# Layer-0 expert mixing split between VectorE and GpSimd, with the output-bias add moved to ScalarE and GpSimd

A Trainium2 kernel in raw Bass, reviewed for correctness before it was run.

## The reference

~~~python
import numpy as np
import jax
import jax.numpy as jnp
def _softmax(x, axis=-1):
    return jax.nn.softmax(x, axis=axis)
def _gelu(x):
    return jax.nn.gelu(x, approximate=True)
def _silu(x):
    return jax.nn.silu(x)
def _sigmoid(x):
    return jax.nn.sigmoid(x)
def _layernorm(x, axis=-1, eps=1e-05):
    m = jnp.mean(x, axis=axis, keepdims=True)
    v = jnp.var(x, axis=axis, keepdims=True)
    return (x - m) / jnp.sqrt(v + eps)
def _scatter_add(tgt, idx, src, axis=0):
    return tgt.at[idx].add(src)
def _segment_sum(src, seg, n):
    return jax.ops.segment_sum(src, seg, n)
kernel_name = 'mk_adj_ffn_d2_adj_r2_12b235'
def setup_inputs(seed: int=0):
    np.random.seed(seed)
    _w = jnp.asarray
    def _rec_inputs():
        import jax
        import jax.numpy as jnp
        _gk = jax.random.key(seed)
        x = -0.0005207 + 1.001 * jax.random.normal(jax.random.fold_in(_gk, 1), (2048, 128), jnp.float32)
        _w = (1.0 + jnp.arange(2048, dtype=jnp.float32)) ** (-0.5)
        _w = _w / _w.mean()
        _pij = jnp.clip(0.000976562 * _w[:, None] * _w[None, :], 0.0, 1.0)
        _a = jax.random.uniform(jax.random.fold_in(_gk, 2), (2048, 2048)) < _pij
        adj = _a.astype(jnp.int32)
        return (x, adj)
    x, adj = _rec_inputs()
    def _L0_gnn_setup():
        import math
        import jax, jax.numpy as jnp
        import numpy as np
        N = 4096
        F_IN = 128
        F_OUT = 128
        key = jax.random.key(seed)
        ks = jax.random.split(key, 9)
        s = 1.0 / math.sqrt(F_IN)
        return {'x': jax.random.normal(ks[0], (N, F_IN), dtype=jnp.float32), 'adj': jax.random.randint(ks[1], (N, N), 0, 2, dtype=jnp.int32), 'Wq': jax.random.uniform(ks[2], (F_OUT, F_IN), jnp.float32, -s, s), 'bq': jax.random.uniform(ks[3], (F_OUT,), jnp.float32, -s, s), 'Wk': jax.random.uniform(ks[4], (F_OUT, F_IN), jnp.float32, -s, s), 'bk': jax.random.uniform(ks[5], (F_OUT,), jnp.float32, -s, s), 'Wv': jax.random.uniform(ks[6], (F_OUT, F_IN), jnp.float32, -s, s), 'bv': jax.random.uniform(ks[7], (F_OUT,), jnp.float32, -s, s)}
    _L0_gnn_all = _L0_gnn_setup()
    _L0_gnn_in = {k: v for k, v in _L0_gnn_all.items() if k in ('Wq', 'bq', 'Wk', 'bk', 'Wv', 'bv')}
    del _L0_gnn_all
    def _L0_ffn_setup():
        import jax, jax.numpy as jnp
        import numpy as np
        NUM_EXPERTS = 8
        TOP_K = 2
        B, S, D = (8, 4096, 128)
        def _moe(tokens, router_w, w1, b1, w2, b2):
            N = tokens.shape[0]
            E = router_w.shape[0]
            logits = tokens.astype(jnp.float32) @ router_w.astype(jnp.float32).T
            probs = jax.nn.softmax(logits, axis=-1)
            rw, re = jax.lax.top_k(probs, TOP_K)
            if TOP_K > 1:
                rw = rw / jnp.maximum(rw.sum(-1, keepdims=True), 1e-12)
            rw = rw.astype(tokens.dtype)
            combine = jnp.zeros((N, E), tokens.dtype).at[jnp.arange(N)[:, None], re].set(rw)
            out = tokens
            for e in range(E):
                h = jax.nn.gelu(tokens @ w1[e] + b1[e], approximate=False)
                y = h @ w2[e] + b2[e]
                out = out + combine[:, e:e + 1] * y
            return out
        key = jax.random.key(seed)
        ks = jax.random.split(key, 4)
        scale = 1.0 / np.sqrt(D).astype(np.float32)
        return {'input_embeddings': jax.random.normal(ks[0], (B, S, D), jnp.float32), 'router_w': jax.random.normal(ks[1], (NUM_EXPERTS, D), jnp.float32) * scale, 'w1': jax.random.normal(ks[2], (NUM_EXPERTS, D, D), jnp.float32) * scale, 'b1': jnp.zeros((NUM_EXPERTS, D), jnp.float32), 'w2': jax.random.normal(ks[3], (NUM_EXPERTS, D, D), jnp.float32) * scale, 'b2': jnp.zeros((NUM_EXPERTS, D), jnp.float32)}
    _L0_ffn_all = _L0_ffn_setup()
    _L0_ffn_in = {k: v for k, v in _L0_ffn_all.items() if k in ('router_w', 'w1', 'b1', 'w2', 'b2')}
    del _L0_ffn_all
    def _L1_gnn_setup():
        import jax, jax.numpy as jnp
        import numpy as np
        ALPHA = 0.2
        NEG_FILL = -9000000000000000.0
        key = jax.random.key(seed)
        k_h, k_adj, k_W, k_a = jax.random.split(key, 4)
        N, D_IN, D_OUT = (4096, 128, 128)
        h = jax.random.normal(k_h, (N, D_IN), dtype=jnp.float32)
        adj = jax.random.randint(k_adj, (N, N), 0, 2, dtype=jnp.int32)
        W = jax.random.normal(k_W, (D_IN, D_OUT), dtype=jnp.float32) * (1.414 * np.sqrt(2.0 / (D_IN + D_OUT)))
        a = jax.random.normal(k_a, (2 * D_OUT, 1), dtype=jnp.float32) * (1.414 * np.sqrt(2.0 / (2 * D_OUT + 1)))
        return {'h': h, 'adj': adj, 'W': W, 'a': a}
    _L1_gnn_all = _L1_gnn_setup()
    _L1_gnn_in = {k: v for k, v in _L1_gnn_all.items() if k in ('W', 'a')}
    del _L1_gnn_all
    def _L1_ffn_setup():
        import jax, jax.numpy as jnp
        import numpy as np
        D_MODEL = 128
        EXPERT_DIM = 256
        NUM_EXPERTS = 8
        TOP_K = 2
        SEQ_LEN = 1024
        BATCH = 2
        key = jax.random.key(seed)
        ks = jax.random.split(key, 8)
        s = 0.02
        x = jax.random.normal(ks[0], (SEQ_LEN, BATCH, D_MODEL), dtype=jnp.float32)
        Wg = jax.random.normal(ks[1], (D_MODEL, NUM_EXPERTS), dtype=jnp.float32) * s
        bg = jax.random.normal(ks[2], (NUM_EXPERTS,), dtype=jnp.float32) * s
        bias = jnp.zeros((NUM_EXPERTS,), dtype=jnp.float32)
        W1 = jax.random.normal(ks[3], (NUM_EXPERTS, D_MODEL, EXPERT_DIM), dtype=jnp.float32) * s
        b1 = jax.random.normal(ks[4], (NUM_EXPERTS, EXPERT_DIM), dtype=jnp.float32) * s
        W2 = jax.random.normal(ks[5], (NUM_EXPERTS, EXPERT_DIM, D_MODEL), dtype=jnp.float32) * s
        b2 = jax.random.normal(ks[6], (NUM_EXPERTS, D_MODEL), dtype=jnp.float32) * s
        return {'x': x, 'Wg': Wg, 'bg': bg, 'bias': bias, 'W1': W1, 'b1': b1, 'W2': W2, 'b2': b2}
    _L1_ffn_all = _L1_ffn_setup()
    _L1_ffn_in = {k: v for k, v in _L1_ffn_all.items() if k in ('Wg', 'bg', 'bias', 'W1', 'b1', 'W2', 'b2')}
    del _L1_ffn_all
    return {'x': x, 'adj': adj, 'L0_gnn_Wq': _L0_gnn_in['Wq'], 'L0_gnn_bq': _L0_gnn_in['bq'], 'L0_gnn_Wk': _L0_gnn_in['Wk'], 'L0_gnn_bk': _L0_gnn_in['bk'], 'L0_gnn_Wv': _L0_gnn_in['Wv'], 'L0_gnn_bv': _L0_gnn_in['bv'], 'L0_ffn_router_w': _L0_ffn_in['router_w'], 'L0_ffn_w1': _L0_ffn_in['w1'], 'L0_ffn_b1': _L0_ffn_in['b1'], 'L0_ffn_w2': _L0_ffn_in['w2'], 'L0_ffn_b2': _L0_ffn_in['b2'], 'L1_gnn_W': _L1_gnn_in['W'], 'L1_gnn_a': _L1_gnn_in['a'], 'L1_ffn_Wg': _L1_ffn_in['Wg'], 'L1_ffn_bg': _L1_ffn_in['bg'], 'L1_ffn_bias': _L1_ffn_in['bias'], 'L1_ffn_W1': _L1_ffn_in['W1'], 'L1_ffn_b1': _L1_ffn_in['b1'], 'L1_ffn_W2': _L1_ffn_in['W2'], 'L1_ffn_b2': _L1_ffn_in['b2']}
def reference(x, adj, L0_gnn_Wq, L0_gnn_bq, L0_gnn_Wk, L0_gnn_bk, L0_gnn_Wv, L0_gnn_bv, L0_ffn_router_w, L0_ffn_w1, L0_ffn_b1, L0_ffn_w2, L0_ffn_b2, L1_gnn_W, L1_gnn_a, L1_ffn_Wg, L1_ffn_bg, L1_ffn_bias, L1_ffn_W1, L1_ffn_b1, L1_ffn_W2, L1_ffn_b2):
    import jax
    import jax.numpy as jnp
    def _L0_gnn_ref(x, adj, Wq, bq, Wk, bk, Wv, bv):
        import math
        import jax, jax.numpy as jnp
        import numpy as np
        N = 4096
        F_IN = 128
        F_OUT = 128
        q = x @ Wq.T + bq
        k = x @ Wk.T + bk
        v = x @ Wv.T + bv
        d = q.shape[-1]
        scores = q @ k.T / jnp.sqrt(jnp.asarray(d, q.dtype))
        neg = jnp.asarray(-9000000000000000.0, scores.dtype)
        scores = jnp.where(adj > 0, scores, neg)
        attention = jax.nn.softmax(scores, axis=-1)
        att = attention @ v
        return jax.nn.elu(att)
    def _L0_ffn_ref(input_embeddings, router_w, w1, b1, w2, b2):
        import jax, jax.numpy as jnp
        import numpy as np
        NUM_EXPERTS = 8
        TOP_K = 2
        B, S, D = (8, 4096, 128)
        def _moe(tokens, router_w, w1, b1, w2, b2):
            N = tokens.shape[0]
            E = router_w.shape[0]
            logits = tokens.astype(jnp.float32) @ router_w.astype(jnp.float32).T
            probs = jax.nn.softmax(logits, axis=-1)
            rw, re = jax.lax.top_k(probs, TOP_K)
            if TOP_K > 1:
                rw = rw / jnp.maximum(rw.sum(-1, keepdims=True), 1e-12)
            rw = rw.astype(tokens.dtype)
            combine = jnp.zeros((N, E), tokens.dtype).at[jnp.arange(N)[:, None], re].set(rw)
            out = tokens
            for e in range(E):
                h = jax.nn.gelu(tokens @ w1[e] + b1[e], approximate=False)
                y = h @ w2[e] + b2[e]
                out = out + combine[:, e:e + 1] * y
            return out
        b, s, d = input_embeddings.shape
        tokens = input_embeddings.reshape(b * s, d)
        return _moe(tokens, router_w, w1, b1, w2, b2).reshape(b, s, d)
    def _L1_gnn_ref(h, adj, W, a):
        import jax, jax.numpy as jnp
        import numpy as np
        ALPHA = 0.2
        NEG_FILL = -9000000000000000.0
        d_out = W.shape[1]
        Wh = h @ W
        Wh1 = Wh @ a[:d_out]
        Wh2 = Wh @ a[d_out:]
        e = Wh1 + Wh2.T
        e = jnp.where(e > 0, e, ALPHA * e)
        scores = jnp.where(adj > 0, e, NEG_FILL)
        attention = jax.nn.softmax(scores, axis=1)
        h_prime = attention @ Wh
        return jax.nn.elu(h_prime)
    def _L1_ffn_ref(x, Wg, bg, bias, W1, b1, W2, b2):
        import jax, jax.numpy as jnp
        import numpy as np
        D_MODEL = 128
        EXPERT_DIM = 256
        NUM_EXPERTS = 8
        TOP_K = 2
        SEQ_LEN = 1024
        BATCH = 2
        x_flat = x.reshape(-1, D_MODEL)
        gate_logits = x_flat @ Wg + bg + bias
        topk_vals, topk_idx = jax.lax.top_k(gate_logits, TOP_K)
        topk_w = jax.nn.softmax(topk_vals, axis=-1)
        combine = (jax.nn.one_hot(topk_idx, NUM_EXPERTS, dtype=x.dtype) * topk_w[..., None]).sum(axis=1)
        h = jax.nn.relu(jnp.einsum('td,edh->teh', x_flat, W1) + b1)
        y = jnp.einsum('teh,ehd->ted', h, W2) + b2
        out = jnp.einsum('ted,te->td', y, combine)
        return out.reshape(x.shape)
    x = x + _L0_gnn_ref(_layernorm(x, axis=-1), adj, L0_gnn_Wq, L0_gnn_bq, L0_gnn_Wk, L0_gnn_bk, L0_gnn_Wv, L0_gnn_bv)
    x = x + _L0_ffn_ref(_layernorm(x, axis=-1)[None], L0_ffn_router_w, L0_ffn_w1, L0_ffn_b1, L0_ffn_w2, L0_ffn_b2)[0]
    x = x + _L1_gnn_ref(_layernorm(x, axis=-1), adj, L1_gnn_W, L1_gnn_a)
    x = x + _L1_ffn_ref(_layernorm(x, axis=-1)[None], L1_ffn_Wg, L1_ffn_bg, L1_ffn_bias, L1_ffn_W1, L1_ffn_b1, L1_ffn_W2, L1_ffn_b2)[0]
    return x
_drawn_inputs = setup_inputs
def setup_inputs(seed=0):
    import zlib
    import numpy as np
    out = dict(_drawn_inputs(seed))
    spreads = {'L0_ffn_b1': (0.0, 0.322), 'L0_ffn_b2': (0.0, 0.1), 'L1_ffn_bias': (0.0, 0.8)}
    factors = {'L0_gnn_bq': 7.058,
     'L0_gnn_bk': 8.0,
     'L1_ffn_Wg': 3.79,
     'L1_ffn_bg': 8.0,
     'L1_ffn_W1': 4.303,
     'L1_ffn_b1': 8.0,
     'L1_ffn_W2': 3.564,
     'L1_ffn_b2': 8.0}
    for name, (base, spread) in spreads.items():
        noise = np.random.default_rng([zlib.crc32(name.encode()), seed]).standard_normal(out[name].shape)
        drawn = base * np.exp(spread * noise) if base else spread * noise
        out[name] = jnp.asarray(drawn.astype(out[name].dtype))
    for name, factor in factors.items():
        out[name] = (out[name] * factor).astype(out[name].dtype)
    return out
~~~

## The kernel before

This version passed the check below.

Parts that the change does not touch are left out, as marked.

~~~python
import concourse.bass as bass
from concourse import mybir
from contextlib import ExitStack
P = 128
N = 2048
D = 128
TILES = N // P
GROUP = 4
GROUPS = TILES // GROUP
PAIR = 2
GW = GROUP * P
CHUNKS = N // GW
EXPERTS = 8
WSCALE = 64.0
MASKED = -9.0e15
SLOPE = 0.2
EPS = 1e-5
H_RING = 8
H16_RING = 8
def two_layer_graph_moe(nc, a, out):
    f32, f16, bf16, i32 = mybir.dt.float32, mybir.dt.float16, mybir.dt.bfloat16, mybir.dt.int32
    ALU, ACT, AX = mybir.AluOpType, mybir.ActivationFunctionType, mybir.AxisListType
    ctx = ExitStack()
    with ctx:
        def sb(name, shape, dt=f32):
            return ctx.enter_context(nc.sbuf_tensor(name, shape, dt))
        def sem(name):
            return ctx.enter_context(nc.semaphore(name))
        x = sb("x", [P, TILES, D])
        xT = sb("xT", [P, GROUPS, 2, GW], f16)
        slotA = sb("slotA", [P, 2, N], i32)
        adj_slot = slotA
        bent = slotA[:, :, :].bitcast(f32)
        slotB = sb("slotB", [P, 2, N])
        qk = slotB[:, :, :].bitcast(f16)
        qT = [qk[:, 0, 0:N], qk[:, 0, N:2 * N]]
        kT = [qk[:, 1, 0:N], qk[:, 1, N:2 * N]]
        mask_slot = sb("mask_slot", [P, 2, N], bf16)
        mask_all = sb("mask_all", [P, TILES, N], bf16)
        z = sb("z", [P, 2, N])
        pT = sb("pT", [P, 2, TILES, PAIR * P])
        pT16 = pT[:, :, :, :].bitcast(f16).rearrange("p w t (s n) -> p w t s n", s=2)
        v = sb("v", [P, TILES, D])
        v16 = v[:, :, :].bitcast(f16).rearrange("p t (s d) -> p t s d", s=2)
# ... lines 45 to 66 left out
        LATE_TILES = 8
# ... lines 68 to 96 left out
        bank = [ctx.enter_context(nc.psum_tensor(f"bank{i}", [P, GW], f32)) for i in range(8)]
        def tiles_of(b):
            return bank[b][:, :].rearrange("p (u d) -> p u d", d=D)
        consts_made = sem("consts_made")
# ... lines 101 to 113 left out
        def held(who, eng, *waits):
            for s, n in waits:
                need(eng, s, n)
            if any(not isinstance(n, int) for _, n in waits):
                eng.sem_inc(resumed[who], 1)
        class NormChain:
# ... lines 120 to 137 left out
        def norm_stats(dve, ch, i, g, *ready):
# ... lines 139 to 143 left out
            for u in range(GROUP):
                dve.bn_aggr(ch.mv[:, u, :], ch.stats[:, u, :]).then_inc(ch.aggregated, 1)
        def norm_rstd(gp, ch, i):
            held("gp", gp, (ch.aggregated, GROUP * i + GROUP), (ch.rstd_done, i))
            gp.tensor_scalar(ch.var[:, :], ch.mv[:, :, 1], EPS, None, ALU.add).then_inc(ch.var_done, 1)
            held("gp", gp, (ch.var_done, i + 1), (ch.centred, GROUP * i))
            gp.tensor_tensor(ch.rstd[:, :], ch.var[:, :], minus_half[:, :], ALU.pow).then_inc(ch.rstd_done, 1)
        def norm_centre_dve(dve, ch, i, g):
            held("dve", dve, (ch.rstd_done, i + 1), (ch.turned, i))
            for u in range(GROUP):
                dve.tensor_scalar(ch.xn[:, u, :], x[:, GROUP * g + u, :], ch.mv[:, u, 0:1],
                                  ch.rstd[:, u:u + 1], ALU.subtract, ALU.mult).then_inc(ch.centred, 1)
        def norm_turn(pe, ch, i, b, *bank_free):
            held("pe", pe, (ch.centred, GROUP * i + GROUP), *bank_free)
# ... lines 158 to 160 left out
        def norm_hi(act, ch, i, g, b):
            held("act", act, (ch.turned, i + 1))
            act.activation(xT[:, g, 0, :], bank[b][:, :], ACT.Copy).then_inc(ch.hi_done, 1)
        def norm_lo(dve, ch, i, g, b):
            held("dve", dve, (ch.hi_done, i + 1))
# ... lines 166 to 175 left out
        QSCALE = float(D) ** -0.5
        QKV_BANKS = ((0, 1, 2), (3, 6, 7))
        def tiles_in(g):
            return range(GROUP * g, GROUP * g + GROUP)
        def first_stats_dve(dve, g):
            dve.wait_ge(x_loaded[g], 16)
            for n in tiles_in(g):
                dve.bn_stats(first["stats"][:, n, :], x[:, n, :]).then_inc(post.stats_done, 1)
            dve.wait_ge(post.stats_done, GROUP * (g + 1))
            for n in tiles_in(g):
                dve.bn_aggr(first["mv"][:, n, :], first["stats"][:, n, :]).then_inc(post.aggregated, 1)
        def first_rstd_gp(gp, g):
            mine = slice(GROUP * g, GROUP * (g + 1))
            gp.wait_ge(post.aggregated, GROUP * (g + 1))
            gp.tensor_scalar(first["var"][:, mine], first["mv"][:, mine, 1], EPS, None, ALU.add)\
              .then_inc(post.var_done, 1)
            gp.wait_ge(post.var_done, g + 1)
            gp.tensor_tensor(first["rstd"][:, mine], first["var"][:, mine], minus_half[:, :], ALU.pow)\
              .then_inc(post.rstd_done, 1)
        def first_centre_dve(dve, g):
            dve.wait_ge(post.rstd_done, g + 1)
            if g >= 2:
                dve.wait_ge(post.turned, g - 1)
            for n in tiles_in(g):
                dve.tensor_scalar(first_xn[g % 2][:, n % GROUP, :], x[:, n, :], first["mv"][:, n, 0:1],
                                  first["rstd"][:, n:n + 1], ALU.subtract, ALU.mult).then_inc(post.centred, 1)
        def first_turn_pe(pe, g):
            pe.wait_ge(post.centred, GROUP * (g + 1))
            if g >= 2:
                pe.wait_ge(post.lo_done, g - 1)
            for u in range(GROUP):
                mm = pe.transpose(bank[4 + g % 2][:, u * P:(u + 1) * P], first_xn[g % 2][:, u, :], ident[:, :])
            mm.then_inc(post.turned, 1)
        def first_hi_act(act, g):
            act.wait_ge(post.turned, g + 1)
            act.activation(xT[:, g, 0, :], bank[4 + g % 2][:, :], ACT.Copy).then_inc(post.hi_done, 1)
        def first_lo_dve(dve, g):
            dve.wait_ge(post.hi_done, g + 1)
            dve.tensor_tensor(xT[:, g, 1, :], bank[4 + g % 2][:, :], xT[:, g, 0, :], ALU.subtract)\
               .then_inc(post.lo_done, 1)
        def qkv_pe(pe, g):
            pe.wait_ge(post.lo_done, g + 1)
            banks = QKV_BANKS[g % 2]
            for w, done, read in ((0, q_ready, q_float), (1, k_ready, k_float)):
# ... lines 220 to 231 left out
        def qkv_act(act, g):
# ... lines 233 to 239 left out
            act.wait_ge(q_float, g + 1)
            act.activation(qT[0][:, mine], qf[0][:, mine], ACT.Copy).then_inc(q_hi, 1)
            act.wait_ge(k_float, g + 1)
            act.activation(kT[0][:, mine], qf[1][:, mine], ACT.Copy).then_inc(k_hi, 1)
        def v_dve(dve, g):
            dve.wait_ge(v_ready, g + 1)
            dve.scalar_tensor_tensor(vf[:, GROUP * g:GROUP * (g + 1), :], tiles_of(QKV_BANKS[g % 2][2]), 1.0 / WSCALE,
                                     bvb[:, :].unsqueeze(1).broadcast_to([P, GROUP, D]),
                                     ALU.mult, ALU.add).then_inc(v_done, 1)
        def v_hi_act(act, g):
            mine = slice(GROUP * g, GROUP * (g + 1))
            act.wait_ge(v_done, g + 1)
            act.activation(v16[:, mine, 0, :], vf[:, mine, :], ACT.Copy).then_inc(v_hi, 1)
        def v_lo_gp(gp, g):
            mine = slice(GROUP * g, GROUP * (g + 1))
            gp.wait_ge(v_hi, g + 1)
            gp.tensor_tensor(v16[:, mine, 1, :], vf[:, mine, :], v16[:, mine, 0, :], ALU.subtract).then_inc(v_lo, 1)
        def qk_lo_gp(gp, g):
            mine = slice(g * GW, (g + 1) * GW)
            gp.wait_ge(q_hi, g + 1)
            gp.tensor_tensor(qT[1][:, mine], qf[0][:, mine], qT[0][:, mine], ALU.subtract).then_inc(q_lo, 1)
            gp.wait_ge(k_hi, g + 1)
            gp.tensor_tensor(kT[1][:, mine], qf[1][:, mine], kT[0][:, mine], ALU.subtract).then_inc(k_lo, 1)
        AHEAD_MASK = (1, 2)
        class Attention:
# ... lines 265 to 271 left out
        STEPS = TILES // 2
        QUARTERS = TILES // 4
# ... lines 274 to 305 left out
        GP_COLS, DVE_COLS = slice(0, N // 2), slice(N // 2, N)
# ... lines 307 to 323 left out
        def masked_max0(dve, A, g, u):
# ... lines 325 to 327 left out
            for c in range(CHUNKS):
                held("dve", dve, (A.s["scores_ready"], CHUNKS * n + c + 1))
                dve.tensor_tensor_reduce(z[:, w, c * GW:(c + 1) * GW], bank[c][:, :],
                                         mask_slot[:, w, c * GW:(c + 1) * GW], 1.0, -3.0e38,
                                         ALU.add, ALU.max, mx4[:, w, c:c + 1]).then_inc(A.s["masked"], 1)
            held("dve", dve, (A.s["masked"], CHUNKS * (n + 1)))
            dve.tensor_reduce(neg_max[:, w:w + 1], mx4[:, w, :], AX.X, ALU.max, negate=True)\
               .then_inc(A.s["max_negated"], 1)
        FRONT = (GROUPS - 1) * GW
        HEAD = AHEAD_MASK[1]
# ... lines 338 to 347 left out
        def leaky_dve(dve, A, g, u):
            n = GROUP * g + u
            held("dve", dve, (A.s["masked"], n - 1))
            dve.scalar_tensor_tensor(bent[:, u % 2, FRONT:N], bcast_b02[:, :], neg_a[:, bass.ts(n, 1)],
                                     bcast_b[:, FRONT:N], ALU.add, ALU.max).then_inc(A.s["back_done"], 1)
        def head_dve(dve, A):
            for u in range(HEAD):
                dve.wait_ge(A.s["front_done"], u + 1)
                dve.wait_ge(slot_sem(A, "mask_loaded", u), 16)
                dve.tensor_tensor_reduce(z_of(A, u)[:, 0:FRONT], bent[:, u, 0:FRONT], mask_slot[:, u, 0:FRONT], 1.0,
                                         -3.0e38, ALU.add, ALU.max, mx4[:, u, 0:1]).then_inc(head_masked, 1)
            dve.wait_ge(b_done, GROUPS)
            dve.wait_ge(b02_done, 1)
            for u in range(HEAD):
                leaky_dve(dve, A, 0, u)
                dve.wait_ge(A.s["back_done"], u + 1)
                dve.tensor_tensor_reduce(z_of(A, u)[:, FRONT:N], bent[:, u, FRONT:N], mask_slot[:, u, FRONT:N], 1.0,
                                         -3.0e38, ALU.add, ALU.max, mx4[:, u, 1:2]).then_inc(A.s["masked"], 1)
                dve.wait_ge(head_masked, u + 1)
                dve.wait_ge(A.s["masked"], u + 1)
# ... lines 368 to 370 left out
        def masked_max1(dve, A, g, u):
# ... lines 372 to 375 left out
            dve.tensor_tensor_reduce(z_of(A, u), bent[:, w, :], mask_slot[:, w, :], 1.0, -3.0e38,
                                     ALU.add, ALU.max, mx4[:, w, 0:1]).then_inc(A.s["masked"], 1)
            held("dve", dve, (A.s["masked"], n + 1))
            dve.tensor_scalar(neg_max[:, u:u + 1], mx4[:, w, 0:1], -1.0, None, ALU.mult)\
# ... lines 380 to 385 left out
        SPILLS = ("dve", "act", "dve", "act")
# ... lines 387 to 394 left out
        def spill(eng, who, A, g, u, quarters=range(QUARTERS)):
            n, pair = GROUP * g + u, 2 * g + u // 2
            for q in quarters:
# ... lines 398 to 408 left out
                if A is at[0]:
                    eng.activation(pT16[:, u // 2, keys, 0, rows], src, ACT.Copy).then_inc(A.s["spilled_hi"], 1)
                    continue
                dst = pT[:, u // 2, keys, rows]
                if who == "act":
                    eng.activation(dst, src, ACT.Copy).then_inc(A.s[f"spilled{q % 2}"], 1)
                else:
                    eng.tensor_copy(dst, src).then_inc(A.s[f"spilled{q % 2}"], 1)
        def invert_dve(dve, A, g, u):
            n, pair = GROUP * g + u, 2 * g + u // 2
            held("dve", dve, (A.s["exp_done"], n + 1), (A.s["normed"], PAIR * (pair - 1)))
            dve.reciprocal(rinv[:, u:u + 1], rowsum[:, u:u + 1]).then_inc(A.s["inverted"], 1)
        def values_pe(pe, A, pair, w, part, parts):
            if part == 0:
                held("pe", pe, (A.s["spilled0"], 2 * PAIR * (pair + 1)), (A.s["spilled1"], 2 * PAIR * (pair + 1)))
# ... lines 424 to 446 left out
        def elu_start_dve(dve, A, pair, w):
# ... lines 448 to 453 left out
            held("dve", dve, (A.s["normed"], PAIR * (pair + 1)))
            dve.tensor_scalar(att_neg[:, mine, :], att[:, mine, :], 0.0, None, ALU.min).then_inc(A.s["neg_done"], 1)
            dve.scalar_tensor_tensor(pair_x(pair), att[:, mine, :], 0.0, pair_x(pair), ALU.max, ALU.add)\
               .then_inc(A.s["added"], 1)
        def elu_act(act, A, pair, w):
            held("act", act, (A.s["neg_done"], pair + 1))
            mine = slice(PAIR * w, PAIR * w + PAIR)
            act.activation(att_neg[:, mine, :], att_neg[:, mine, :], ACT.Exp).then_inc(A.s["neg_exp"], 1)
        def elu_end_dve(dve, A, pair, w):
            held("dve", dve, (A.s["neg_exp"], pair + 1), (A.s["added"], pair + 1))
# ... lines 464 to 469 left out
        GATE_STEPS = 18
# ... lines 471 to 480 left out
        def gate_dve(dve, layer, i, g, b, k):
            T, M = {n: t[:, :, :] for n, t in gt.items()}, {n: t[:, :] for n, t in gm.items()}
# ... lines 483 to 533 left out
            elif k == 14:
                after(13)
                ins = dve.tensor_tensor(M["gate2"], M["e2"], M["gate1"], ALU.mult)
            elif k == 15:
                after(13)
                ins = dve.tensor_tensor(T["first"], T["first"], wide(gm["gate1"]), ALU.mult)
            elif k == 16:
                after(15)
                ins = dve.tensor_tensor(T["second"], T["second"], wide(gm["gate2"]), ALU.mult)
            elif k == 17:
                after(17, (ct_ready, i))
                ins = dve.tensor_tensor(gate_slot[:, :, :], T["first"], T["second"], ALU.add)
            else:
                after(18, (gates_kept, i))
                dve.tensor_scalar(gates[:, bass.ts(g, GROUP), :], gate_slot[:, :, :], (1.0, 1.0 / WSCALE)[layer],
                                  None, ALU.mult).then_inc(gates_kept, 1)
                return
            ins.then_inc(gate_step, 1)
        def gates_act(act, i):
            held("act", act, (gate_step, GATE_STEPS * i + 8))
            act.activation(gm["e2"][:, :], gm["max2"][:, :], ACT.Exp).then_inc(gate_exp, 1)
        def bias2_turn_pe(pe, i, b):
            held("pe", pe, (gate_step, GATE_STEPS * (i + 1)))
            for u in range(GROUP):
                mm = pe.transpose(bank[b][0:EXPERTS, u * P:(u + 1) * P], gate_slot[:, u, :], ident[:, :])
            mm.then_inc(ct_ready, 1)
        def bias2_act(act, i, b):
            held("act", act, (ct_ready, i + 1), (b2_ready, i))
            act.activation(cT[:, :], bank[b][0:EXPERTS, :], ACT.Copy).then_inc(ct_copied, 1)
        def bias2_pe(pe, layer, i, b):
            held("pe", pe, (ct_copied, i + 1))
            for u in range(GROUP):
                mm = pe.matmul(bank[b][:, u * P:(u + 1) * P], cT[:, u * P:(u + 1) * P],
                               (b2a, b2b)[layer][:, :], start=True, stop=True)
            mm.then_inc(b2_ready, 1)
        def skip_gp(gp, i, g):
            held("gp", gp, (pre.centred, GROUP * (i + 1)))
            gp.tensor_tensor(x[:, bass.ts(g, GROUP), :], x[:, bass.ts(g, GROUP), :], pre.xn[:, :, :], ALU.add)\
               .then_inc(skip_added, 1)
        def bias2_dve(dve, layer, i, g, b, *x_ready):
            held("dve", dve, (b2_ready, i + 1), *x_ready, (skip_added, g + 1 if layer == 0 else GROUPS))
            dve.tensor_tensor(x[:, bass.ts(g, GROUP), :], x[:, bass.ts(g, GROUP), :], tiles_of(b), ALU.add)\
               .then_inc(b2_added, 1)
        hid = [pT[:, 0, 2 * r:2 * r + 2, :].rearrange("p t n -> p (t n)") for r in range(H_RING)]
        hid16 = [pT[:, 1, 2 * r:2 * r + 2, :].bitcast(f16).rearrange("p t n -> p (t n)")
                 .rearrange("p (s n) -> p s n", s=2) for r in range(H16_RING)]
        hid_hi, hid_lo = sem("hid_hi"), sem("hid_lo")
# ... lines 581 to 593 left out
        def hidden_pe(pe, layer, i, g, e):
            X = ex[layer]
# ... lines 596 to 604 left out
        def fire_act(act, layer, g, e):
            X = ex[layer]
            for k in range(X.halves):
                m = X.m * g + X.halves * e + k
                r = (X.halves * e + k) % H_RING
                free = [(X.mixed_in, EXPERTS * g + e + 1 - H_RING), (hid_lo, m + 1 - H_RING)][layer]
                held("act", act, (X.hidden, m + 1), free)
                b = (X.halves * e + k) % X.hidden_banks
                act.activation(hid[r], bank[b][:, :], (ACT.Gelu, ACT.Relu)[layer],
                               bias=(b1a[:, e:e + 1], b1b[:, 2 * e + k:2 * e + k + 1])[layer],
                               scale=1.0 / WSCALE).then_inc(X.fired, 1)
            if layer == 1:
                hid_hi_act(act, g, e)
        def output_bank(X, e):
            return X.hidden_banks + e % X.output_banks
        def bank_before(X, e):
            if e >= X.output_banks:
                return e - X.output_banks
            return max(o for o in range(EXPERTS) if output_bank(X, o) == output_bank(X, e)) - EXPERTS
        def mix_pe(pe, layer, g, e):
            X = ex[layer]
            b = output_bank(X, e)
            ready = [(X.fired, EXPERTS * g + e + 1), (hid_lo, X.m * g + X.halves * (e + 1))][layer]
            held("pe", pe, ready,
                 (X.added, GROUP * (EXPERTS * g + bank_before(X, e) + 1)),
                 *[(b2_added, GROUPS * layer + 1)] * (isinstance(g, int) and g == 0 and b == FIRST_BANK))
            for u in range(GROUP):
                mine, y = slice(u * P, (u + 1) * P), bank[b][:, u * P:(u + 1) * P]
                if layer == 0:
                    mm = pe.matmul(y, hid[e % H_RING][:, mine], w2a[:, e, :], start=True, stop=True)
                else:
                    for k in range(X.halves):
                        m = X.halves * e + k
                        for n, (s, t) in enumerate(SPLIT3):
                            mm = pe.matmul(y, hid16[m % H16_RING][:, s, mine], w2b[t][:, m * D:(m + 1) * D],
                                           start=k == 0 and n == 0, stop=k == X.halves - 1 and n == 2)
            mm.then_inc(X.mixed_in, 1)
        def hid_hi_act(act, g, e):
            X = ex[1]
            for k in range(X.halves):
                m = X.halves * e + k
                held("act", act, (X.fired, X.m * g + m + 1),
                     (X.mixed_in, EXPERTS * g + e + 1 - H16_RING // X.halves))
                act.activation(hid16[m % H16_RING][:, 0, :], hid[m % H_RING], ACT.Copy).then_inc(hid_hi, 1)
        def hid_lo_gp(gp, g, e):
            X = ex[1]
            for k in range(X.halves):
                m = X.halves * e + k
                held("gp", gp, (hid_hi, X.m * g + m + 1))
                gp.tensor_tensor(hid16[m % H16_RING][:, 1, :], hid[m % H_RING], hid16[m % H16_RING][:, 0, :],
                                 ALU.subtract).then_inc(hid_lo, 1)
        def add_dve(dve, layer, i, g, e, u):
            X = ex[layer]
            if u == 0:
                ready = [(X.mixed_in, EXPERTS * g + e + 1), (X.added, GROUP * (EXPERTS * g + e))]
                if e == 0:
                    ready += [(gates_kept, i + 1), (b2_added, i), (skip_added, g + 1 if layer == 0 else GROUPS)]
                if e == BIAS_AT + 2:
                    ready += [(b2_added, i + 1)]
                held("dve", dve, *ready)
            b, n = output_bank(X, e), GROUP * g + u
            dve.scalar_tensor_tensor(x[:, n, :], bank[b][:, u * P:(u + 1) * P],
                                     gates[:, n, e:e + 1], x[:, n, :], ALU.mult, ALU.add).then_inc(X.added, 1)
        wh_ready, wh_done = sem("wh_ready"), sem("wh_done")
        b_ready, b_done, a_ready, a_done = sem("b_ready"), sem("b_done"), sem("a_ready"), sem("a_done")
        b02_done, head_masked = sem("b02_done"), sem("head_masked")
        w_a_ready, w_a_copied, w_a_rep = sem("w_a_ready"), sem("w_a_copied"), sem("w_a_rep")
        def w_a_pe(pe):
            pe.wait_ge(w1a_loaded, 80)
            pe.wait_ge(rest_loaded, 128)
            pe.wait_ge(q_float, GROUPS)
            pe.wait_ge(k_float, GROUPS)
            pe.matmul(bank[6][:, 0:2], wT, acol[:, :], start=True, stop=True).then_inc(w_a_ready, 1)
        def w_a_dve(dve):
            dve.wait_ge(w_a_ready, 1)
            dve.tensor_copy(w_acol[:, :], bank[6][:, 0:2]).then_inc(w_a_copied, 1)
            dve.wait_ge(w_a_copied, 1)
            dve.tensor_scalar(w_arep[:, :], ident[:, :], 0.0, w_acol[:, 1:2], ALU.mult, ALU.add).then_inc(w_a_rep, 1)
        def b_pe(pe, g):
            held("pe", pe, (post.lo_done, GROUPS + g + 1))
# ... lines 685 to 687 left out
        def b_act(act, g):
            held("act", act, (b_ready, g + 1))
            if isinstance(g, int) and g == GROUPS - 1:
                act.activation(bcast_b02[:, :], bank[6][:, :], ACT.Copy, scale=SLOPE / WSCALE).then_inc(b02_done, 1)
            act.activation(bcast_b[:, bass.ts(g, GW)], bank[6][:, :], ACT.Copy, scale=1.0 / WSCALE)\
               .then_inc(b_done, 1)
# ... lines 694 to 726 left out
        LOADED = len(early_splits)
        early_splits += w_a_splits
        N_EARLY = len(early_splits)
        def split_act(act, splits):
            for raw, hi, lo in splits:
                act.activation(hi, raw, ACT.Copy, scale=WSCALE).then_inc(split_hi, 1)
        def split_dve(dve, splits, base):
            for n, (raw, hi, lo) in enumerate(splits):
                dve.wait_ge(split_hi, base + n + 1)
                dve.scalar_tensor_tensor(lo, raw, WSCALE, hi, ALU.mult, ALU.subtract).then_inc(split_lo, 1)
        FIRST_BANK, PRE_BANK, POST_BANK = 3, 7, 6
        def before(g, u, pairs):
            pair, w = 2 * g + u // 2 - pairs, (u // 2 + pairs) % 2
            return pair, w, not (isinstance(pair, int) and pair < 0)
        def attention_pe(pe, layer):
            A = at[layer]
            i = GROUPS * layer
            def body(g, last):
                for u in range(GROUP):
                    if layer == 0 and not (last and u == GROUP - 1):
# ... lines 747 to 782 left out
        def attention_dve(dve, layer):
            A = at[layer]
            i = GROUPS * layer
            def body(g, last):
                for u in range(GROUP):
                    pair, w, there = before(g, u, 2)
# ... lines 789 to 818 left out
            else:
                masked_max0(dve, A, 0, 0)
                w_a_dve(dve)
                dve.wait_ge(rest_loaded, 128)
                dve.tensor_tensor(gbias[:, :], gbias[:, :], gbias2[:, :], ALU.add).then_inc(bias_made, 1)
                dve.wait_ge(bias_made, 2)
            body(0, False)
# ... lines 826 to 838 left out
        def attention_act(act, layer):
            A = at[layer]
            i = GROUPS * layer
            def body(g, last):
                for u in range(GROUP):
                    pair, w, there = before(g, u, 2)
# ... lines 845 to 854 left out
                    if layer == 1:
                        if not (last and u + 3 >= GROUP):
                            bend_act(act, A, g + (u + 3) // GROUP, (u + 3) % GROUP)
                        spill(act, "act", A, g, u, (2, 3))
                        if last:
                            if u == 0:
                                act.wait_ge(late_w_loaded, 32)
                            split_act(act, late_splits[u:u + 1])
            exp_act(act, A, 0, 0)
            if layer == 0:
                act.wait_ge(w_a_rep, 1)
                split_act(act, early_splits[LOADED:])
            if layer == 1:
                bend_act(act, A, 0, 2)
            body(0, False)
            with act.Fori(1, GROUPS - 1) as g:
                body(g, False)
            body(GROUPS - 1, True)
            norm_hi(act, pre, i, 0, FIRST_BANK)
            pairs = TILES // PAIR
            out_act(act, A, pairs - 2, 0)
            elu_act(act, A, pairs - 2, 0)
            gates_act(act, i)
            out_act(act, A, pairs - 1, 1)
            bias2_act(act, i, FIRST_BANK)
            elu_act(act, A, pairs - 1, 1)
        GATES_AT = 5
        SLOTS = GROUP * (EXPERTS - GATES_AT)
        BIAS_AT = 2
        BIAS_BANK = (5, 6)
        AHEAD = 2
        def experts_pe(pe, layer, g, first, last):
            i, j = GROUPS * layer + g, g - 1
            post_on = layer == 0 and not first
            def beside(e):
                if not last:
                    if e == 3:
                        norm_turn(pe, pre, i + 1, PRE_BANK, (at[layer].s["normed"], TILES))
                    if e == GATES_AT:
                        gates_pe(pe, layer, i + 1, g + 1, PRE_BANK)
                if not first:
                    if e == BIAS_AT:
                        bias2_turn_pe(pe, i, BIAS_BANK[layer])
                    if e == BIAS_AT + 1:
                        bias2_pe(pe, layer, i, BIAS_BANK[layer])
                if post_on:
                    post_pe(pe, j, e - 4)
            for e in range(EXPERTS):
                beside(e)
                if e + AHEAD < EXPERTS:
                    hidden_pe(pe, layer, i, g, e + AHEAD)
                elif not last:
                    hidden_pe(pe, layer, i + 1, g + 1, e + AHEAD - EXPERTS)
                mix_pe(pe, layer, g, e)
# ... lines 909 to 919 left out
        def post_act(act, j, step):
            if step == 0:
                norm_hi(act, post, GROUPS + j, j, POST_BANK)
            if step == 2:
                b_act(act, j)
            if step == 3:
                a_act(act, j)
            if step == 4:
                wh_act(act, j)
        def post_dve(dve, j, step):
            if step == -3:
                norm_stats(dve, post, GROUPS + j, j, (ex[0].added, GROUP * EXPERTS * (j + 1)))
            if step == -2:
                norm_centre_dve(dve, post, GROUPS + j, j)
            if step == 1:
                norm_lo(dve, post, GROUPS + j, j, POST_BANK)
        def experts_act(act, layer, g, first, last):
            i, j = GROUPS * layer + g, g - 1
            for e in range(EXPERTS + 1):
                if not last:
                    if e == 3:
                        norm_hi(act, pre, i + 1, g + 1, PRE_BANK)
                if not first and e == BIAS_AT:
                    bias2_act(act, i, BIAS_BANK[layer])
                if layer == 0 and not first:
                    post_act(act, j, e - 4)
                if not last and e == 7:
                    gates_act(act, i + 1)
                if e < EXPERTS:
                    if e + AHEAD < EXPERTS:
                        fire_act(act, layer, g, e + AHEAD)
                    elif not last:
                        fire_act(act, layer, g + 1, e + AHEAD - EXPERTS)
        def experts_dve(dve, layer, g, first, last):
            i, j = GROUPS * layer + g, g - 1
            for e in range(EXPERTS + 1):
                if not last:
                    if e == 0:
                        norm_stats(dve, pre, i + 1, g + 1, (at[layer].s["x_done"], PAIR * (g + 2)))
                    if e == 1:
                        norm_centre_dve(dve, pre, i + 1, g + 1)
                    if e == 4:
                        norm_lo(dve, pre, i + 1, g + 1, PRE_BANK)
                if not first and e == BIAS_AT + 2:
                    bias2_dve(dve, layer, i, g, BIAS_BANK[layer], (ex[layer].added, GROUP * (EXPERTS * g + e)))
                if layer == 0 and not first:
                    post_dve(dve, j, e - 4)
                if e < EXPERTS:
                    for u in range(GROUP):
                        add_dve(dve, layer, i, g, e, u)
                        slot = GROUP * (e - GATES_AT) + u
                        if not last and slot >= 0:
                            for k in range((GATE_STEPS + 1) * slot // SLOTS, (GATE_STEPS + 1) * (slot + 1) // SLOTS):
                                gate_dve(dve, layer, i + 1, g + 1, PRE_BANK, k)
        def over_groups(eng, body):
            body(0, True, False)
            with eng.Fori(1, GROUPS - 1) as g:
                body(g, False, False)
            body(GROUPS - 1, False, True)
        block = ctx.enter_context(nc.Block())
        @block.sync
        def _(sp):
            for t in range(GROUPS):
                sp.dma_start(x[:, GROUP * t:GROUP * t + GROUP, :],
                             a["x"][GW * t:GW * (t + 1), :].rearrange("(u p) d -> p u d", p=P)).then_inc(x_loaded[t], 16)
            A = at[0]
            adj_load(sp, A, 0, 0)
            adj_load(sp, A, 0, 1)
            for dst, name in ((g_raw[:, 0, :], "router"), (g_raw[:, 1, :], "wg"), (wa_raw, "wa"), (wT, "wT"),
                              (w1a_raw, "w1a")):
                sp.dma_start(dst, a[name]).then_inc(w1a_loaded, 16)
            for dst, name in ((w2a[:, :, :], "w2a"), (b1a[:, :], "b1a"), (b1b[:, :], "b1b"), (b2a[:, :], "b2a"),
                              (b2b[:, :], "b2b"), (acol[:, :], "acol")):
                sp.dma_start(dst, a[name]).then_inc(rest_loaded, 16)
            for dst, name in ((gbias[:, :], "bg"), (gbias2[:, :], "gate_bias")):
                sp.dma_start(dst, a[name].partition_broadcast(P)).then_inc(rest_loaded, 16)
            def stream(g, last):
                for u in range(GROUP):
                    mask_keep(sp, A, g, u)
# ... lines 999 to 1007 left out
            A = at[1]
# ... lines 1009 to 1020 left out
            for g in range(GROUPS):
                sp.wait_ge(ex[1].added, GROUP * EXPERTS * (g + 1))
                sp.dma_start(out[GW * g:GW * (g + 1), :].rearrange("(u p) d -> p u d", p=P),
                             x[:, GROUP * g:GROUP * g + GROUP, :]).then_inc(stored, 16)
            sp.wait_ge(stored, 16 * GROUPS)
        @block.gpsimd
        def _(gp):
            gp.memset(minus_half[:, :], -0.5).then_inc(consts_made, 1)
            gp.memset(ident[:, :], 0.0).then_inc(consts_made, 1)
            for e in range(EXPERTS):
                gp.memset(order[:, :, e], float(EXPERTS - e)).then_inc(consts_made, 1)
            gp.wait_ge(consts_made, 2 + EXPERTS)
            gp.affine_select(out=ident[:, :], in_=ident[:, :], compare_op=ALU.not_equal, fill=1.0, base=0,
                             pattern=[[-1, P]], channel_multiplier=1).then_inc(consts_made, 1)
            for g in range(GROUPS):
                first_rstd_gp(gp, g)
            for g in range(GROUPS):
                qk_lo_gp(gp, g)
            A = at[0]
            mask_gp(gp, A, 0, 2)
            for g in range(GROUPS):
                v_lo_gp(gp, g)
            mask_gp(gp, A, 0, 3)
            with gp.Fori(1, GROUPS) as g:
                for u in range(GROUP):
                    mask_gp(gp, A, g, u)
            def pre_gp(layer, g):
                norm_rstd(gp, pre, GROUPS * layer + g)
                if layer == 0:
                    skip_gp(gp, g, g)
            def post_gp(j):
                norm_rstd(gp, post, GROUPS + j)
            pre_gp(0, 0)
            pre_gp(0, 1)
            with gp.Fori(1, GROUPS - 1) as g:
                pre_gp(0, g + 1)
                post_gp(g - 1)
            post_gp(GROUPS - 2)
            norm_rstd(gp, post, 2 * GROUPS - 1)
            A = at[1]
            for u in range(GROUP):
                leaky_gp(gp, A, 0, u)
            with gp.Fori(1, GROUPS) as g:
                for u in range(GROUP):
                    leaky_gp(gp, A, g, u)
            pre_gp(1, 0)
            for e in range(AHEAD):
                hid_lo_gp(gp, 0, e)
            def experts1_gp(g, first, last):
                for e in range(EXPERTS):
                    if e == 1 and not last:
                        pre_gp(1, g + 1)
                    if e + AHEAD < EXPERTS:
                        hid_lo_gp(gp, g, e + AHEAD)
                    elif not last:
                        hid_lo_gp(gp, g + 1, e + AHEAD - EXPERTS)
            over_groups(gp, experts1_gp)
        @block.scalar
        def _(act):
# ... lines 1080 to 1132 left out
        def _(dve):
# ... lines 1134 to 1138 left out
            dve.wait_ge(qkv_w_loaded, 64)
            dve.tensor_scalar(bqs[:, :], bq[:, :], QSCALE, None, ALU.mult).then_inc(bias_made, 1)
            split_dve(dve, early_splits[:1], 0)
            first_lo_dve(dve, 0)
# ... lines 1143 to 1160 left out
def kernel(**inputs):
# ... lines 1162 to 1193 left out
    for name, array in laid.items():
        array = np.ascontiguousarray(array)
        arrays[f"in_{name}"] = array
        aps[name] = nc.dram_tensor(f"in_{name}", array.shape, mybir.dt.from_np(array.dtype), kind="ExternalInput").ap()
    out = nc.dram_tensor("out_0", i["x"].shape, mybir.dt.float32, kind="ExternalOutput").ap()
# ... lines 1199 to 1202 left out
~~~

## The change

In layer 0, VectorE did both the gate multiplication and the accumulation into `x`, tile by tile. The change leaves VectorE with two wide multiplications per expert, out of PSUM into a four-deep ring in the idle half of `pT`. GpSimd then does one add per expert into `x`, so PSUM banks are freed as soon as the products are taken. The second-layer bias of groups 1 to 3 is copied out of PSUM by ScalarE and added by GpSimd, and GpSimd's norm and skip work is woven into the same expert loop.

~~~diff
--- before.py
+++ after.py
@@ -16,8 +16,9 @@
 SLOPE = 0.2
 EPS = 1e-5
 H_RING = 8
 H16_RING = 8
+Y_RING = 4
 def two_layer_graph_moe(nc, a, out):
     f32, f16, bf16, i32 = mybir.dt.float32, mybir.dt.float16, mybir.dt.bfloat16, mybir.dt.int32
     ALU, ACT, AX = mybir.AluOpType, mybir.ActivationFunctionType, mybir.AxisListType
     ctx = ExitStack()
@@ -552,9 +553,9 @@
         def gates_act(act, i):
             held("act", act, (gate_step, GATE_STEPS * i + 8))
             act.activation(gm["e2"][:, :], gm["max2"][:, :], ACT.Exp).then_inc(gate_exp, 1)
         def bias2_turn_pe(pe, i, b):
-            held("pe", pe, (gate_step, GATE_STEPS * (i + 1)))
+            held("pe", pe, (gate_step, GATE_STEPS * (i + 1)), (b2_added, i))
             for u in range(GROUP):
                 mm = pe.transpose(bank[b][0:EXPERTS, u * P:(u + 1) * P], gate_slot[:, u, :], ident[:, :])
             mm.then_inc(ct_ready, 1)
         def bias2_act(act, i, b):
@@ -625,9 +626,10 @@
             X = ex[layer]
             b = output_bank(X, e)
             ready = [(X.fired, EXPERTS * g + e + 1), (hid_lo, X.m * g + X.halves * (e + 1))][layer]
             held("pe", pe, ready,
-                 (X.added, GROUP * (EXPERTS * g + bank_before(X, e) + 1)),
+                 ((weighed, 2 * (EXPERTS * g + bank_before(X, e) + 1)),
+                  (X.added, GROUP * (EXPERTS * g + bank_before(X, e) + 1)))[layer],
                  *[(b2_added, GROUPS * layer + 1)] * (isinstance(g, int) and g == 0 and b == FIRST_BANK))
             for u in range(GROUP):
                 mine, y = slice(u * P, (u + 1) * P), bank[b][:, u * P:(u + 1) * P]
                 if layer == 0:
@@ -652,8 +654,35 @@
                 m = X.halves * e + k
                 held("gp", gp, (hid_hi, X.m * g + m + 1))
                 gp.tensor_tensor(hid16[m % H16_RING][:, 1, :], hid[m % H_RING], hid16[m % H16_RING][:, 0, :],
                                  ALU.subtract).then_inc(hid_lo, 1)
+        HALF = GROUP // 2
+        weighed = sem("weighed")
+        weighed_y = [pT[:, 1, 2 * r:2 * r + 2, :].rearrange("p t (h d) -> p (t h) d", d=D) for r in range(Y_RING)]
+        bias_y = pT[:, 1, 2 * Y_RING:2 * Y_RING + 2, :].rearrange("p t (h d) -> p (t h) d", d=D)
+        bias_copied = sem("bias_copied")
+        def weigh_dve(dve, g, e, half):
+            X = ex[0]
+            if half == 0:
+                held("dve", dve, (X.mixed_in, EXPERTS * g + e + 1), (gates_kept, g + 1),
+                     (X.added, GROUP * (EXPERTS * g + e + 1 - Y_RING)))
+            mine = slice(half * HALF, (half + 1) * HALF)
+            dve.tensor_tensor(weighed_y[e % Y_RING][:, mine, :], tiles_of(output_bank(X, e))[:, mine, :],
+                              gates[:, bass.ts(2 * g + half, HALF), e:e + 1].broadcast_to([P, HALF, D]), ALU.mult)\
+               .then_inc(weighed, 1)
+        def add_gp(gp, g, e):
+            held("gp", gp, (weighed, 2 * (EXPERTS * g + e + 1)),
+                 (b2_added, g + 1 if (isinstance(g, int) and g == 0) or e > BIAS_AT + 3 else g),
+                 (skip_added, g + 1))
+            mine = x[:, bass.ts(g, GROUP), :]
+            gp.tensor_tensor(mine, mine, weighed_y[e % Y_RING], ALU.add).then_inc(ex[0].added, GROUP)
+        def bias2_copy_act(act, g, b):
+            held("act", act, (b2_ready, g + 1), (b2_added, g))
+            act.activation(bias_y, tiles_of(b), ACT.Copy).then_inc(bias_copied, 1)
+        def bias2_gp(gp, g, e):
+            held("gp", gp, (bias_copied, g), (ex[0].added, GROUP * (EXPERTS * g + e)))
+            mine = x[:, bass.ts(g, GROUP), :]
+            gp.tensor_tensor(mine, mine, bias_y, ALU.add).then_inc(b2_added, 1)
         def add_dve(dve, layer, i, g, e, u):
             X = ex[layer]
             if u == 0:
                 ready = [(X.mixed_in, EXPERTS * g + e + 1), (X.added, GROUP * (EXPERTS * g + e))]
@@ -878,9 +907,8 @@
             out_act(act, A, pairs - 1, 1)
             bias2_act(act, i, FIRST_BANK)
             elu_act(act, A, pairs - 1, 1)
         GATES_AT = 5
-        SLOTS = GROUP * (EXPERTS - GATES_AT)
         BIAS_AT = 2
         BIAS_BANK = (5, 6)
         AHEAD = 2
         def experts_pe(pe, layer, g, first, last):
@@ -940,8 +968,10 @@
                     if e == 3:
                         norm_hi(act, pre, i + 1, g + 1, PRE_BANK)
                 if not first and e == BIAS_AT:
                     bias2_act(act, i, BIAS_BANK[layer])
+                if layer == 0 and not first and e == BIAS_AT + 2:
+                    bias2_copy_act(act, g, BIAS_BANK[0])
                 if layer == 0 and not first:
                     post_act(act, j, e - 4)
                 if not last and e == 7:
                     gates_act(act, i + 1)
@@ -959,18 +989,23 @@
                     if e == 1:
                         norm_centre_dve(dve, pre, i + 1, g + 1)
                     if e == 4:
                         norm_lo(dve, pre, i + 1, g + 1, PRE_BANK)
-                if not first and e == BIAS_AT + 2:
+                if layer == 1 and not first and e == BIAS_AT + 2:
                     bias2_dve(dve, layer, i, g, BIAS_BANK[layer], (ex[layer].added, GROUP * (EXPERTS * g + e)))
                 if layer == 0 and not first:
                     post_dve(dve, j, e - 4)
                 if e < EXPERTS:
-                    for u in range(GROUP):
-                        add_dve(dve, layer, i, g, e, u)
-                        slot = GROUP * (e - GATES_AT) + u
+                    parts = (2, GROUP)[layer]
+                    slots = parts * (EXPERTS - GATES_AT)
+                    for part in range(parts):
+                        if layer == 0:
+                            weigh_dve(dve, g, e, part)
+                        else:
+                            add_dve(dve, layer, i, g, e, part)
+                        slot = parts * (e - GATES_AT) + part
                         if not last and slot >= 0:
-                            for k in range((GATE_STEPS + 1) * slot // SLOTS, (GATE_STEPS + 1) * (slot + 1) // SLOTS):
+                            for k in range((GATE_STEPS + 1) * slot // slots, (GATE_STEPS + 1) * (slot + 1) // slots):
                                 gate_dve(dve, layer, i + 1, g + 1, PRE_BANK, k)
         def over_groups(eng, body):
             body(0, True, False)
             with eng.Fori(1, GROUPS - 1) as g:
@@ -1047,16 +1082,21 @@
             def pre_gp(layer, g):
                 norm_rstd(gp, pre, GROUPS * layer + g)
                 if layer == 0:
                     skip_gp(gp, g, g)
-            def post_gp(j):
-                norm_rstd(gp, post, GROUPS + j)
+            def experts0_gp(g, first, last):
+                for e in range(EXPERTS):
+                    if e == 0 and not last:
+                        norm_rstd(gp, pre, g + 1)
+                    if e == 1 and not first:
+                        norm_rstd(gp, post, GROUPS + g - 1)
+                    if e == 2 and not last:
+                        skip_gp(gp, g + 1, g + 1)
+                    if e == BIAS_AT + 3 and not first:
+                        bias2_gp(gp, g, e)
+                    add_gp(gp, g, e)
             pre_gp(0, 0)
-            pre_gp(0, 1)
-            with gp.Fori(1, GROUPS - 1) as g:
-                pre_gp(0, g + 1)
-                post_gp(g - 1)
-            post_gp(GROUPS - 2)
+            over_groups(gp, experts0_gp)
             norm_rstd(gp, post, 2 * GROUPS - 1)
             A = at[1]
             for u in range(GROUP):
                 leaky_gp(gp, A, 0, u)
~~~

## The check

The check is the build for the chip, then a run in the instruction-level simulator with its race detector on. The run must end, and the outputs must be finite and agree with the reference within bounds. The ways it can end:

A. it passes
B. a data race: two accesses to the same memory (SBUF, PSUM or DRAM) that nothing orders, a PSUM bank conflict among them
C. a semaphore race: a wait that different increments can meet, or an increment or clear that is not ordered with a wait and can change what the wait sees
D. deadlock or hang: instructions wait on each other for ever, whether the build finds the cycle, the simulator stops, or the run times out
E. NaN or inf turns up in an output or on the way
F. wrong values: finite, but they differ from the reference by more than the check allows
G. a read of memory that was never written or still holds another tile's data, or an access out of bounds
H. the build refuses the kernel: no space, an operand or instruction that the hardware rules do not allow, or a check of the builder such as low-precision accumulation
I. the chip stops the program with an error

## The review, before the run

**Accumulation into `x` on GpSimd (least trusted).** Every `add_gp(g, e)` reads and rewrites the same `x[:, bass.ts(g, GROUP), :]`. Its waits are `weighed`, `b2_added` and `skip_added`. None of them covers the previous add.

- `weighed >= 2*(8g+e+1)` says only that VectorE made this product. `weigh_dve` itself waits for `added >= 4*(8g+e-3)`, which is the add four experts back.
- For g=0, e=1 that number is -8, so there is no wait at all. `add_gp(0,1)` needs `weighed>=4`, `b2_added>=1` and `skip_added>=1`. All three can hold while `add_gp(0,0)` is still writing.
- The replaced `add_dve` carried `(X.added, GROUP * (EXPERTS * g + e))` for exactly this. The new function dropped it.

The bias has the same gap. `bias2_gp` is issued at e=5 just before `add_gp(g,5)`, yet the wait for `g + 1` starts only at `e > BIAS_AT + 3`, which is 6. For g>=1 the add at e=5 waits only for `b2_added >= g`.

Elsewhere the kernel waits on an engine's own semaphore for such pairs, on GpSimd too. `norm_rstd` waits for `var_done` before `pow`, and for `rstd_done` before rewriting `var`. The `affine_select` on `ident` waits for `consts_made`, and `bias2_gp` waits for `added`. The counter-argument is in the Trainium skill's GPSIMD Engine Reference: each Q7 core owns its 16 partitions, and the stale read it reports is across cores. Both adds use the same partitions, so a detector that trusts per-core order would accept them.

**Ring `weighed_y`.** Slot e%4 is rewritten after the add of e-4, and 8 is a multiple of 4, so groups join correctly. Safe.

**`pT[:, 1]` reuse.** Layer-0 `hid` uses only `pT[:, 0]`. The last attention reads are on PE before `mix_pe`, and `weigh_dve` waits for `mixed_in`. Layer-1 spills follow the post chain, which waits for `added >= 128`. Safe.

**Output banks.** `mix_pe` waits for both halves, `2*(8g+bank_before+1)`. Total `weighed` is 2\*8\*4 = 64. Safe.

**Bias bank 5 and `bias_y`.** The PE transpose now waits for `b2_added >= g`, which implies that ScalarE's copy was read. `bias_copied` is g after group g, as `bias2_gp` asks. `bias2_copy_act` waits for `b2_ready >= g+1` and for the old `bias_y` to be consumed. Safe.

**`pre.xn`.** VectorE no longer waits for `skip_added` in the loop. For g>=1, `weigh_dve(g,0)` waits for add 4 of group g-1, which GpSimd issues after `skip_gp(g)` at e=2. `rstd_done` also comes later in GpSimd's stream. Ordered, given in-order completion. For g=0, `bias2_dve` waits for `skip_added`.

**`added` counts.** One increment of `GROUP` per expert gives 32 per group, matching the post wait `GROUP*EXPERTS*(j+1)`. An increment of 4 on a compute instruction is new among the lines shown, a small build risk.

**Deadlock.** GpSimd issues the pre `norm_rstd` at e=0 and the post one at e=1, where VectorE produces their statistics before the matching `weigh_dve`. ScalarE's copy at e=4 needs PE's e=3. `bias2_gp` needs only that copy and adds 0 to 4. Gate steps still end at 6, 12 and 19 after experts 5, 6 and 7. No cycle found.

**Shapes and numerics.** Product operands are [P,2,128] with gates broadcast over the last axis. The GpSimd add is [P,4,128] fp32 and touches no PSUM. The `bass.ts(2*g+half, 2)` slice names tiles 4g+2·half onward. Rounding changes only slightly. Safe.

Chances: A 0.36, B 0.50, C 0.03, D 0.04, E 0.01, F 0.02, G 0.01, H 0.02, I 0.01.

Forecast: B.

## The result

The version failed with a data race.

~~~text
RaceCondition: Single-core race (core 0)
READ(x) without proper synchronization with prior op WRITE(x) which is Pool instruction #56, but this READ is only synchronized with Pool instructions through #55.
Prior Instruction I-417 :  PL TensorTensor out=[dt.float32@x_set:[[2048, 128], [1, 512]]] in=[dt.float32@x_set:[[2048, 128], [1, 512]], dt.float32@pT_set+4096:[[8192, 128], [1, 512]]] op=AluOpType.add  update:S[exp0_added]+=4
Current Instruction I-421 :  PL TensorTensor out=[dt.float32@x_set:[[2048, 128], [1, 512]]] in=[dt.float32@x_set:[[2048, 128], [1, 512]], dt.float32@pT_set+4608:[[8192, 128], [1, 512]]] op=AluOpType.add  update:S[exp0_added]+=4
~~~

## The repair

A later version passed the same check. Against the failing version:

~~~diff
--- before.py
+++ after.py
@@ -664,20 +664,20 @@
             X = ex[0]
             if half == 0:
                 held("dve", dve, (X.mixed_in, EXPERTS * g + e + 1), (gates_kept, g + 1),
                      (X.added, GROUP * (EXPERTS * g + e + 1 - Y_RING)))
             mine = slice(half * HALF, (half + 1) * HALF)
             dve.tensor_tensor(weighed_y[e % Y_RING][:, mine, :], tiles_of(output_bank(X, e))[:, mine, :],
                               gates[:, bass.ts(2 * g + half, HALF), e:e + 1].broadcast_to([P, HALF, D]), ALU.mult)\
                .then_inc(weighed, 1)
         def add_gp(gp, g, e):
-            held("gp", gp, (weighed, 2 * (EXPERTS * g + e + 1)),
-                 (b2_added, g + 1 if (isinstance(g, int) and g == 0) or e > BIAS_AT + 3 else g),
+            held("gp", gp, (weighed, 2 * (EXPERTS * g + e + 1)), (ex[0].added, GROUP * (EXPERTS * g + e)),
+                 (b2_added, g + 1 if (isinstance(g, int) and g == 0) or e >= BIAS_AT + 3 else g),
                  (skip_added, g + 1))
             mine = x[:, bass.ts(g, GROUP), :]
             gp.tensor_tensor(mine, mine, weighed_y[e % Y_RING], ALU.add).then_inc(ex[0].added, GROUP)
         def bias2_copy_act(act, g, b):
             held("act", act, (b2_ready, g + 1), (b2_added, g))
             act.activation(bias_y, tiles_of(b), ACT.Copy).then_inc(bias_copied, 1)
         def bias2_gp(gp, g, e):
             held("gp", gp, (bias_copied, g), (ex[0].added, GROUP * (EXPERTS * g + e)))
             mine = x[:, bass.ts(g, GROUP), :]
~~~

## Why

**The fault.** `add_gp` updates `x` in place: `gp.tensor_tensor(mine, mine, weighed_y[e % Y_RING], ALU.add)`. Within a group, each add after the first therefore reads what the previous one wrote. Its waits were `weighed`, `b2_added` and `skip_added`, and none of them reports the previous add. The replaced `add_dve` waits for `(X.added, GROUP * (EXPERTS * g + e))`; the new function had no such wait.

**Placing the message.** Both instructions touch `x_set:[[2048, 128], [1, 512]]` with no offset, so both work on group 0. `pT` has 2\*16\*256 = 8192 elements per partition, so `pT[:, 1]` starts at 4096 and each ring slot is 2\*256 = 512 long. `pT_set+4096` is slot 0 and `pT_set+4608` is slot 1. The slots fit `add_gp(0,0)` followed by `add_gp(0,1)`.

They would also fit experts 4 and 5. But the first pair already lacks the wait. For experts 4 and 5, moreover, #55 would be `add_gp(0,3)`, while `weigh_dve(0,5)` waits for `added >= 8`, which reaches no further than `add_gp(0,1)`.

**The arithmetic.** `add_gp(0,1)` waits for `weighed >= 4`, `b2_added >= 1` and `skip_added >= 1`. The product comes from `weigh_dve(0,1)`, whose own wait on `added` is 4\*(0+1+1-4) = -8, which asks for nothing. All three waits can hold while the first add is running.

"Only synchronized with Pool instructions through #55" also fits. On VectorE, `norm_centre_dve` for group 1 stands before `weigh_dve(0,1)` and waits for `rstd_done` of that group. That signal comes from the `pow` in `norm_rstd(gp, pre, g + 1)`, which GpSimd issues just before `add_gp(0,0)`. So the chain reaches the instruction before the first add and stops there. Reading #55 as that `pow` is an inference, because `mask_gp` is left out and the Pool instructions cannot be counted from the start.

**The repair.** Two changes, both in `add_gp`:

- `(ex[0].added, GROUP * (EXPERTS * g + e))` makes each add wait for all adds before it. Add number 8g+e needs 4\*(8g+e), which is what the earlier adds at `GROUP` each have produced. For `add_gp(0,1)` that is 4, which only `add_gp(0,0)` can supply. This removes the reported race.
- `e > BIAS_AT + 3` becomes `e >= BIAS_AT + 3`. At e=5 in groups 1 to 3, `bias2_gp` rewrites the same slice of `x` just before `add_gp(g,5)`. The old condition still asked for `b2_added >= g` there, a value already reached. The new `added` wait does not cover `bias2_gp`, which increments `b2_added`. With `g + 1` the add waits for it.

The second gap is of the same kind but does not appear in the shown message, which is about group 0, where `bias2_gp` is not issued. The simulator stopped on the earlier pair, so no run shows the second gap alone.

Both waits are real orderings on completion, so they cure the races under the rule the detector enforces. They add no cycle: the increments that each newly asks for come from instructions that stand earlier in GpSimd's own stream, and the one increment of `b2_added` that VectorE makes in layer 0, for group 0, was already waited for. The other lines in the repair's diff are unchanged context. The version with both passed, which also shows that the rest of the rewrite satisfies this check: the ring, the bias copy and the increment of 4.

**Not settled.** Nothing shows which values the racing add would have read.

## On a chip

The evidence does not settle it. The Trainium skill's GPSIMD Engine Reference says that completion does not hold back the next Pool instruction, but the stale read it reports is of partitions another core wrote, while these two adds use the same partitions with the same access pattern and so stay within each core. Whether a core can overtake its own undrained writes is stated nowhere shown, so the checker's objection is certain and harm on the chip is not.

## The review in hindsight

The review forecast B and named the cause. The deciding step was to list the waits of `add_gp` and ask whether any covers the previous add, then work out -8 for e=1 in group 0. That is the pair the message as a whole fits best. Comparing it with `add_dve`, which carried the missing wait, confirmed the omission. It also found the second gap, at e=5 behind `bias2_gp`, which the repair closes too.

The doubt that kept A at 0.36 was whether the detector accepts program order on GpSimd for the same partitions. The result answers that it does not. The kernel already pointed that way: `norm_rstd` waits for `var_done` between two GpSimd instructions on the same `var`.

One safe finding, on `pre.xn`, rested for g>=1 on "Ordered, given in-order completion". The later version passed without touching that path, so the check raised no objection there.

## What to carry to other kernels

When an accumulation moves to another engine, account for every wait of the old instruction, including the wait on its own previous result. An in-place add reads its predecessor's output, and this detector demands a wait or an explicit drain for that even between consecutive instructions on GpSimd. If a second instruction also updates the accumulator, check that the very next add waits on that instruction's semaphore; an off-by-one in the trip condition leaves one pair open.
